# A change to a kernel

A Trainium2 kernel in raw Bass. Each change is traced through the code before it is run; then its result is given, and at the end why.

## The inputs

From the reference program:

~~~python
kernel_name = 'mk_lm_tower_d1_tok_ids512_r4_3669be'
~~~

The reference program's inputs, by name, type and shape:

~~~text
x: int32 [8, 512]
L0_tok_emb_weight: float32 [125, 128]
L0_tok_conv_weight: float32 [128, 1, 2]
L0_attn_init_states: float32 [4, 64]
L0_attn_A: float32 [64, 64]
L0_attn_B: float32 [128, 256]
L0_attn_C: float32 [256, 128]
L0_attn_D: float32 [128, 128]
L0_ffn_ln_g: float32 [128]
L0_ffn_ln_b: float32 [128]
L0_ffn_attn_w: float32 [128, 128]
L0_ffn_attn_b: float32 [128]
L0_ffn_gate_w: float32 [8, 128]
L0_ffn_fc1_w: float32 [8, 512, 128]
L0_ffn_fc1_b: float32 [8, 512]
L0_ffn_fc2_w: float32 [8, 128, 512]
L0_ffn_fc2_b: float32 [8, 128]
L0_ffn_next_w: float32 [128, 128]
L0_ffn_next_b: float32 [128]
~~~

## The kernel

This version passes the check below. Parts that the changes do not touch are left out, as marked.

~~~python
from contextlib import ExitStack
import concourse.bass as bass
import numpy as np
from concourse import mybir
ALU = mybir.AluOpType
ACT = mybir.ActivationFunctionType
AX = mybir.AxisListType
F32 = mybir.dt.float32
BF16 = mybir.dt.bfloat16
F32R = mybir.dt.float32r
I32 = mybir.dt.int32
P = 128
NB = 8
L = 512
T = 16
NCH = L // T
NG = 2
GB = NB // NG
VOC = 125
NH, DH = 4, 64
NP = NH * DH // P
CH = 128
NE, HID = 8, 512
HC = HID // P
TQ = P // NCH
NQ = T // TQ
EXT = T + 1
HALF = L // 2
QMAX = 127.0
EPS = 1e-5
ROUND = 12582912.0
E2 = float(np.exp(np.float32(2.0)))
NS = 2
LEVELS = NCH.bit_length() - 1
HID_SLOTS = 4
CORR_SLOTS = 4
DVE_ROUND = NB - 2
HT_SLOTS = 4
LAG = 4
PA_COLS = dict(a=P, at=P, b=NP * P, init=NP, ln_g=1, ln_b=1, attn_b=1, next_b=1,
               fc1_b=NE * HC, fc2_b=NE)
PC_COLS = dict(ident=P, iota=1, swap=P)
PB_COLS = dict(nw=CH, c=NP * CH, d=CH, attn=CH)
def spans(cols):
    out, at = {}, 0
    for name, n in cols.items():
        out[name] = slice(at, at + n)
        at += n
    return out, at
PA, PA_N = spans(PA_COLS)
PB, PB_N = spans(PB_COLS)
PC, PC_N = spans(PC_COLS)
def build(nc, ids, emb, conv, pack_a, pack_b, pack_c, fc1, fc2, out):
    with ExitStack() as ctx:
        def sb(name, shape, dt=F32):
            return ctx.enter_context(nc.sbuf_tensor(name, shape, dt))
        def sem(name):
            return ctx.enter_context(nc.semaphore(name))
# ... lines 59 to 63 left out
        with ExitStack() as embedding:
            def sb_embedding(name, shape, dt=F32):
                return embedding.enter_context(nc.sbuf_tensor(name, shape, dt))
# ... lines 67 to 78 left out
        neg_half = sb("neg_half", [P, 2 * NQ])
# ... lines 80 to 92 left out
        with ExitStack() as scan_only:
            def sb_scan(name, shape):
                return scan_only.enter_context(nc.sbuf_tensor(name, shape, F32))
# ... lines 96 to 103 left out
        attn_m = sb("attn_m", [P, CH])
        attn_c = sb("attn_c", [P, 1])
        out_c = sb("out_c", [P, NE])
        X = sb("X", [P, NG, NP * GB, T, NCH])
        corr = sb("corr", [P, CORR_SLOTS, NP * GB, NCH])
        E = sb("E", [P, NG, NP * GB, NCH])
        amax = sb("amax", [P, 2, NP, T])
        peak = sb("peak", [P, NP, T])
        rcp = sb("rcp", [P, NP, T])
        st2 = sb("st2", [P, 2, NQ, 6])
        mv2 = sb("mv2", [P, NB, NQ, 2])
        spread2 = sb("spread2", [P, 2, 2, NQ])
        rstd2 = sb("rstd2", [P, NB, 2, NQ])
        ratio2 = sb("ratio2", [P, 2, 2, NQ])
        shift2 = sb("shift2", [P, 2, NQ])
        with ExitStack() as early:
            def sb_early(name, shape, dt=F32):
                return early.enter_context(nc.sbuf_tensor(name, shape, dt))
            fc2_w = sb_early("fc2_w", [P, NE * HID])
            fc1_w = sb_early("fc1_w", [P, NE * HID])
            ids_i = sb_early("ids_i", [NB, L], I32)
# ... lines 125 to 130 left out
        hT = sb("hT", [P, HT_SLOTS, L])
        xa = sb("xa", [P, NQ * CH])
        xaT_p = [sb(f"xaT_p{s}", [P, 2, 2, HALF], F32R) for s in range(NS)]
        bank = [ctx.enter_context(nc.psum_tensor(f"bank{n}", [P, 512], F32)) for n in range(8)]
# ... lines 135 to 138 left out
        v2_ready, ld_conv = sem("v2_ready"), sem("ld_conv")
# ... lines 140 to 148 left out
        u_t_done, uT_ready = sem("u_t_done"), sem("uT_ready")
        prep_done, prep_ready = sem("prep_done"), sem("prep_ready")
        step_done, x_ready = [sem(f"step_done{g}") for g in range(NG)], [sem(f"x_ready{g}") for g in range(NG)]
        fused_done, fused_ready, corr_ready = sem("fused_done"), sem("fused_ready"), sem("corr_ready")
        init_ready, ends_ready = sem("init_ready"), [sem(f"ends_ready{g}") for g in range(NG)]
        ks_done, ks_ready = [sem(f"ks_done{g}") for g in range(NG)], [sem(f"ks_ready{g}") for g in range(NG)]
        p2_done, x2_ready = [sem(f"p2_done{g}") for g in range(NG)], [sem(f"x2_ready{g}") for g in range(NG)]
        ks_copied, full_ready = sem("ks_copied"), sem("full_ready")
        amax_ready, swap_done, peak_ready, xh_ready = (
            sem("amax_ready"), sem("swap_done"), sem("peak_ready"), sem("xh_ready"))
        y_done, h2_ready, st2_ready, mv2_ready = sem("y_done"), sem("h2_ready"), sem("st2_ready"), sem("mv2_ready")
        rstd2_ready, ratio2_ready, xs_ready = sem("rstd2_ready"), sem("ratio2_ready"), sem("xs_ready")
        centre_ready = sem("centre_ready")
        h_t_done, hT_ready, attn_done, xa_ready = (
            sem("h_t_done"), sem("hT_ready"), sem("attn_done"), sem("xa_ready"))
        xa_t_done, xaT_ready = sem("xa_t_done"), sem("xaT_ready")
        fc1_done, hid_ready, o_done, gel_ready = sem("fc1_done"), sem("hid_ready"), sem("o_done"), sem("gel_ready")
        hid_lo_dve, last_hi_act, late_res_ready = sem("hid_lo_dve"), sem("last_hi_act"), sem("late_res_ready")
        fc1_split, fused_lo_ready, xaT_lo_ready, hid_lo_ready = (
            sem("fc1_split"), sem("fused_lo_ready"), sem("xaT_lo_ready"), sem("hid_lo_ready"))
        res_ready, last_res_ready = sem("res_ready"), sem("last_res_ready")
        stored = [sem("stored0"), sem("stored1")]
        def powers(n0, n1):
            return pw[:, n0:n1 + 1, :].rearrange("p n m -> p (n m)")
# ... lines 173 to 188 left out
        N_POW = len(prep)
        N_PREP = N_POW + 1
        PARTS = ((0, 0), (1, 0), (0, 1))
        def step_of(n):
            return pw[:, T, :] if n == 0 else pk[:, n, :]
        def ks_src(g, lv):
            return E[:, g, :, 0:NCH - 2 ** lv]
        def ks_dst(g, lv):
            return E[:, g, :, 2 ** lv:NCH]
        def ks_bank(g, lv):
            n = NP * GB * (NCH - 2 ** lv)
            return bank[(2, 6)[g]][:, 0:n].rearrange("p (a k) -> p a k", a=NP * GB)
        def x_step(g, i):
            return X[:, g, :, i, :]
        def expert(b, half):
            return (2 * b + half) % NE
        G0_STEPS = (0, 0, 0, 0, 0, 1, 2, 3, 4, 6)
        U_DVE = (2, 2, 2, 2, 2, 4, 4, 4)
        PREP_ROUND = ((1, 0), (1, 0), (1, 0), (1, 1), (1, 1), (1, 2), (1, 1), (1, 1), (1, 1), (1, 0))
        FUSE_STEPS = (6, 7, 8, 9, 12, 13, 14, 15)
        FUSED_FRONT = len(FUSE_STEPS) * NP // HC
        WITH_SECOND = 8
        PLAN = (
# ... lines 212 to 216 left out
        def embed_round_steps(b):
            return range(sum(G0_STEPS[:b]), sum(G0_STEPS[:b + 1]))
        assert sum(map(sum, PREP_ROUND)) == N_POW
        def prep_tasks(b, after):
            first = sum(map(sum, PREP_ROUND[:b])) + (PREP_ROUND[b][0] if after else 0)
            return range(first, first + PREP_ROUND[b][after])
        def numbered(plan):
            done, out = dict(step=LEVELS + WITH_SECOND, doubling=0, fuse=FUSED_FRONT, second=0), []
            for names in plan:
                place = []
                for name in names:
                    place.append((name, done[name]))
                    done[name] += 1
                out.append(place)
            assert done == dict(step=T, doubling=LEVELS, fuse=NE, second=T)
            return out
        plan = numbered(PLAN)
        def scan_work(j, n):
            return plan[8 * (j + 3) + n]
        P2_BANKS = ((4, 5, 0, 1), (6, 7))
        def fuse_bank(e):
            return bank[(0 if e < FUSED_FRONT else 4) + e % 2]
        def second_bank(g, i):
            return bank[P2_BANKS[g][i % len(P2_BANKS[g])]][:, 0:NP * GB * NCH]
        def out_bank(b, half):
            if b == NB - 1:
                return bank[half]
            return bank[0 if b == NB - 3 else 7]
        LAST = 8 * (NB - 1)
        def wait_high(engine, part):
            k = part - LAST
            if k < 0:
                engine.wait_ge(hid_ready, part + 1)
            elif k % 2 == 0:
                engine.wait_ge(last_hi_act, k // 2 + 1)
            else:
                engine.wait_ge(hid_ready, LAST + k // 2 + 1)
        def wait_low(engine, part):
            k = part - 8 * DVE_ROUND
            if k < 0:
                engine.wait_ge(hid_lo_ready, part + 1)
            elif part >= LAST:
                engine.wait_ge(hid_lo_dve, (LAST - 8 * DVE_ROUND) // 2 + part - LAST + 1)
            elif k % 2 == 0:
                engine.wait_ge(hid_lo_ready, 8 * DVE_ROUND + k // 2 + 1)
            else:
                engine.wait_ge(hid_lo_dve, k // 2 + 1)
        with nc.Block() as block:
            @block.sync
            def _(sp):
                sp.dma_start(emb_w[:], emb).then_inc(ld_emb, 16)
                sp.dma_start(ids_i[:], ids).then_inc(ld_ids, 16)
                sp.dma_start(pa[:], pack_a).then_inc(ld_pa, 16)
                sp.dma_start(pw[:, 1, :], pack_a[:, PA["a"]]).then_inc(ld_pa, 16)
                sp.dma_start(pb[:], pack_b).then_inc(ld_pb, 16)
                sp.dma_start(fc2_w[:].rearrange("p (e m) -> p e m", e=NE), fc2).then_inc(ld_fc2, 16)
                sp.dma_start(fc1_w[:], fc1).then_inc(ld_fc1, 16)
                for b in range(NB - 1):
                    if b < NB - 2:
                        sp.wait_ge(res_ready, b + 1)
                    else:
                        sp.wait_ge(late_res_ready, 1)
                    sp.dma_start(out[b], res[:, b % 2, :]).then_inc(stored[b % 2], 16)
                for half in range(2):
                    b, s = NB - 1, slice(half * HALF, (half + 1) * HALF)
                    sp.wait_ge(last_res_ready, half + 1)
                    sp.dma_start(out[b][:, s], res[:, b % 2, s]).then_inc(stored[b % 2], 16)
                sp.wait_ge(stored[0], 16 * (NB // 2))
                sp.wait_ge(stored[1], 16 * (NB // 2 + 1))
            @block.gpsimd
            def _(pool):
                nc.gpsimd.memset(ones1[:], 1.0).then_inc(pool_const, 1)
                nc.gpsimd.memset(neg_half[:], -0.5).then_inc(pool_const, 1)
                nc.gpsimd.memset(ids_b[:], 0.0).then_inc(pool_const, 1)
                nc.gpsimd.memset(onehot[:, :, 0:1], 0.0).then_inc(pool_const, 1)
                link = [0]
                def chained(ins):
                    link[0] += 1
                    ins.then_inc(pool_link, 1)
                    pool.wait_ge(pool_link, link[0])
                pool.wait_ge(pool_const, 4)
                pool.wait_ge(ld_pc, 16)
                nc.gpsimd.tensor_copy(ident_b[:], ident).then_inc(ids_ready, 1)
                pool.wait_ge(ld_ids, 16)
                nc.gpsimd.tensor_copy(ids_b[0:NB, :], ids_i[:]).then_inc(ids_ready, 1)
                pool.wait_ge(ld_pa, 32)
                for g in range(NG):
                    for a in range(NP):
                        nc.gpsimd.tensor_copy(E[:, g, a * GB:(a + 1) * GB, 0],
                                              pa[:, PA["init"]][:, a:a + 1].broadcast_to([P, GB])).then_inc(init_ready, 1)
                for b in range(NB):
                    pool.wait_ge(mv1_ready, b + 1)
                    r = rstd1[:, b, :]
                    chained(nc.gpsimd.tensor_scalar(tmp1[:, 0, :], mv1[:, b, :, 1], EPS, None, ALU.add))
                    chained(nc.gpsimd.tensor_tensor(r, tmp1[:, 0, :], neg_half[:, 0:NQ], ALU.pow))
                    chained(nc.gpsimd.tensor_tensor(tmp1[:, 1, :], mv1[:, b, :, 0], r, ALU.mult))
                    nc.gpsimd.tensor_scalar(shift1[:, b, :], tmp1[:, 1, :], -1.0, None, ALU.mult).then_inc(rstd1_ready, 1)
                for e in range(NE):
                    if e == 0:
                        pool.wait_ge(ld_fc1, 16)
                    s = slice(e * HID, (e + 1) * HID)
                    chained(nc.gpsimd.tensor_copy(fc1_p[0][:, s], fc1_w[:, s]))
                    nc.gpsimd.tensor_tensor(fc1_p[1][:, s], fc1_w[:, s], fc1_p[0][:, s].bitcast(F32),
                                            ALU.subtract).then_inc(fc1_split, 1)
                for j in range(-3, NB):
                    for n in range(8):
                        if 0 <= j < DVE_ROUND or (DVE_ROUND <= j < NB - 1 and n % 2 == 0):
                            m, (half, c) = 8 * j + n, divmod(n, HC)
                            pool.wait_ge(hid_ready, m + 1)
                            if j >= 1:
                                pool.wait_ge(o_done, 2 * (j - 1) + half + 1)
                            nc.gpsimd.tensor_tensor(hid_p[1][:, half, c, :], hid_f[:, m % HID_SLOTS, :],
                                                    hid_p[0][:, half, c, :].bitcast(F32),
                                                    ALU.subtract).then_inc(hid_lo_ready, 1)
                        if j < 0:
                            for what, i in scan_work(j, n):
                                if what == "doubling":
                                    pool.wait_ge(ks_copied, i + 1)
                                    nc.gpsimd.tensor_tensor(ks_dst(1, i), ks_dst(1, i), corr[:, i % 2, :, 2 ** i:NCH],
                                                            ALU.add).then_inc(ks_ready[1], 1)
                                if what == "second":
                                    pool.wait_ge(corr_ready, i + 1)
                                    nc.gpsimd.tensor_tensor(x_step(1, i), x_step(1, i), corr[:, i % CORR_SLOTS],
                                                            ALU.add).then_inc(x2_ready[1], 1)
                        if n == 5 and 1 <= j < NB - 1:
                            o = j - 1
                            pool.wait_ge(gel_ready, o + 1)
                            pool.wait_ge(hT_ready, o + 1)
                            if o >= 2:
                                pool.wait_ge(stored[o % 2], 16 * (o // 2))
                            view = "p (s i k) -> p s i k"
                            nc.gpsimd.tensor_tensor(
                                res[:, o % 2, :].rearrange(view, s=2, i=T), gel[:, o % 2, :].rearrange(view, s=2, i=T),
                                hT[:, o % HT_SLOTS, :].rearrange("p (i s k) -> p s i k", s=2, i=T),
                                ALU.add).then_inc(res_ready, 1)
                        b = j + 2
                        if n == 3 and 0 <= b < NB:
                            pool.wait_ge(v2_ready, b + 1)
                            nc.gpsimd.tensor_tensor(rstd2[:, b, :, :].rearrange("p s q -> p (s q)"),
                                                    spread2[:, b % 2, :, :].rearrange("p s q -> p (s q)"), neg_half[:],
                                                    ALU.pow).then_inc(rstd2_ready, 1)
                            pool.wait_ge(rstd2_ready, b + 1)
                            if b >= 2:
                                pool.wait_ge(xa_ready, b - 1)
                            r0, r1, part = rstd2[:, b, 0, :], rstd2[:, b, 1, :], ratio2[:, b % 2]
                            nc.gpsimd.tensor_tensor(shift2[:, b % 2], mv2[:, b, :, 0], r0, ALU.mult)
                            chained(nc.gpsimd.tensor_tensor(part[:, 1, :], spread2[:, b % 2, 1, :], r1, ALU.mult))
                            nc.gpsimd.tensor_tensor(part[:, 0, :], part[:, 1, :], r0, ALU.mult).then_inc(ratio2_ready, 1)
            @block.scalar
            def _(act):
                act.dma_start(pc[:], pack_c).then_inc(ld_pc, 16)
                act.dma_start(conv_w[:], conv).then_inc(ld_conv, 16)
                act.wait_ge(pool_const, 1)
                nc.scalar.activation(warm[:], ones1[0:1, 0:1], ACT.Gelu)
                def copy_out_prep(t):
                    act.wait_ge(prep_done, t + 1)
                    src = bank[4 + t % 2]
                    if t < N_POW:
                        dst = prep[t][0]
                        nc.scalar.activation(dst, src[:, 0:dst.shape[1]], ACT.Copy).then_inc(prep_ready, 1)
                    else:
                        nc.scalar.activation(attn_m[:], src[:, P:P + CH], ACT.Copy)
                        nc.scalar.activation(attn_c[:], src[:, 0:1], ACT.Identity, bias=pa[:, PA["attn_b"]])
                        nc.scalar.activation(out_c[:], src[:, 1:1 + NE], ACT.Identity,
                                             bias=pa[:, PA["next_b"]]).then_inc(prep_ready, 1)
                def copy_fused(e):
                    act.wait_ge(fused_done, e + 1)
                    nc.scalar.activation(out_p[0][:, e, :], fuse_bank(e)[:], ACT.Copy).then_inc(fused_ready, 1)
                def copy_step(g, i):
                    for a in range(NP):
                        act.wait_ge(step_done[g], NP * i + a + 1)
                        src = bank[6 + a][:, 0:GB * NCH].rearrange("p (b k) -> p b k", k=NCH)
                        s = slice(a * GB, (a + 1) * GB)
                        nc.scalar.activation(X[:, g, s, i, :], src, ACT.Copy).then_inc(x_ready[g], 1)
                        if i == T - 1:
                            nc.scalar.activation(E[:, g, s, 1:NCH], src[:, :, 0:NCH - 1],
                                                 ACT.Copy).then_inc(ends_ready[g], 1)
                act.wait_ge(ld_pa, 32)
                for b in range(NB + 2):
                    if b < NB:
                        act.wait_ge(gat_done, b + 1)
                        if b == 0:
                            act.wait_ge(tab_ready, 1)
                        nc.scalar.activation(h[:, b, :], bank[2][:], ACT.Relu, scale=scale_h[:]).then_inc(h_ready, 1)
                    for t in prep_tasks(b, 0):
                        copy_out_prep(t)
                    if b >= 2:
                        act.wait_ge(u_t_done, b - 1)
                        nc.scalar.activation(uT[:, b - 2, :, :].rearrange("p i k -> p (i k)"), bank[3][:],
                                             ACT.Copy).then_inc(uT_ready, 1)
                    for t in prep_tasks(b, 1):
                        copy_out_prep(t)
                    if 1 <= b <= NB and U_DVE[b - 1] < NQ:
                        act.wait_ge(rstd1_ready, b)
                        if b == 1:
                            act.wait_ge(h_ready, 1)
                        if b >= 3:
                            act.wait_ge(u_t_done, b - 2)
                        for q in range(U_DVE[b - 1], NQ):
                            s = slice(q * CH, (q + 1) * CH)
# ... lines 417 to 426 left out
                def gelu_out(j):
# ... lines 428 to 430 left out
                    if j >= 2:
                        act.wait_ge(res_ready, j - 1)
                    for half in range(2):
                        if last_batch:
                            act.wait_ge(o_done, 2 * j + half + 1)
                        e = expert(j, half)
                        s = slice(half * HALF, (half + 1) * HALF)
# ... lines 438 to 441 left out
                for j in range(-3, NB):
                    for n in range(8):
                        if j < 0:
                            for what, i in scan_work(j, n):
                                if what == "step":
                                    copy_step(1, i)
                                if what == "second":
                                    act.wait_ge(p2_done[1], i + 1)
                                    if i == 0:
                                        act.wait_ge(ks_ready[1], LEVELS)
                                    if i >= CORR_SLOTS:
                                        act.wait_ge(x2_ready[1], i + 1 - CORR_SLOTS)
                                    nc.scalar.activation(corr[:, i % CORR_SLOTS], second_bank(1, i).rearrange(
                                        "p (a k) -> p a k", k=NCH), ACT.Copy).then_inc(corr_ready, 1)
                                if what == "fuse":
                                    copy_fused(i)
                                if what == "doubling":
                                    act.wait_ge(ks_done[1], i + 1)
                                    if i >= 2:
                                        act.wait_ge(ks_ready[1], i - 1)
                                    nc.scalar.activation(corr[:, i % 2, :, 2 ** i:NCH], ks_bank(1, i),
                                                         ACT.Copy).then_inc(ks_copied, 1)
                        if n == LAG - 1 and j >= 1:
                            gelu_out(j - 1)
                        if j >= 0:
                            m, (half, c) = 8 * j + n, divmod(n, HC)
                            act.wait_ge(fc1_done, m + 1)
                            if m >= HID_SLOTS:
                                wait_low(act, m - HID_SLOTS)
                            if j >= 1:
                                act.wait_ge(o_done, 2 * (j - 1) + half + 1)
                            e = expert(j, half)
                            bias = pa[:, PA["fc1_b"]][:, e * HC + c:e * HC + c + 1]
                            src = bank[5 + n % 2][:, 0:HALF]
                            full = nc.scalar.activation(hid_f[:, m % HID_SLOTS, :], src, ACT.Gelu, bias=bias)
                            if j < DVE_ROUND:
                                nc.scalar.activation(hid_p[0][:, half, c, :], src, ACT.Gelu,
                                                     bias=bias).then_inc(hid_ready, 1)
                            else:
                                full.then_inc(full_ready, 1)
                            if j == NB - 1 and n % 2 == 0:
                                nc.scalar.activation(hid_p[0][:, half, c, :], src, ACT.Gelu,
                                                     bias=bias).then_inc(last_hi_act, 1)
                        b = j + 1
                        if n == 1 and 0 <= b < NB:
                            act.wait_ge(xa_t_done, b + 1)
                            if b >= 2:
                                act.wait_ge(fc1_done, 8 * (b - 1))
                            nc.scalar.activation(
                                xaT_p[0][:, b % 2, :, :].rearrange("p s (i k) -> p s i k", i=T),
                                bank[3][:].rearrange("p (i s k) -> p s i k", i=T, s=2),
                                ACT.Identity, bias=attn_c[:]).then_inc(xaT_ready, 1)
                        b = j + 2
                        if n == 3 and 0 <= b < NB:
                            act.wait_ge(h_t_done, b + 1)
                            if b >= HT_SLOTS:
                                act.wait_ge(res_ready, b + 1 - HT_SLOTS)
                            nc.scalar.activation(hT[:, b % HT_SLOTS, :], bank[4][:], ACT.Copy).then_inc(hT_ready, 1)
                gelu_out(NB - 1)
            @block.vector
            def _(dve):
                link = [0]
                def chained(ins):
                    link[0] += 1
                    ins.then_inc(dve_link, 1)
                    dve.wait_ge(dve_link, link[0])
                dve.wait_ge(ld_emb, 16)
                nc.vector.tensor_reduce(amax_e[:], emb_w[:], AX.X, ALU.max,
                                        apply_absolute_value=True).then_inc(amax_e_ready, 1)
                dve.wait_ge(ld_conv, 16)
                chained(nc.vector.tensor_reduce(amax_c[:], conv_w[:], AX.X, ALU.max, apply_absolute_value=True))
# ... lines 513 to 515 left out
                nc.vector.tensor_scalar(taps[:, 0:2 * CH], taps[:, 0:2 * CH], -ROUND, None,
                                        ALU.add).then_inc(taps_ready, 1)
                dve.wait_ge(amax_t_done, 1)
                chained(nc.vector.tensor_reduce(amax_all[:], bank[6][:, 0:VOC], AX.X, ALU.max))
# ... lines 520 to 529 left out
                nc.vector.tensor_tensor(scale_h[:], scale_e[:], bank[7][:, 2 * CH:2 * CH + 1], ALU.mult)
                nc.vector.tensor_tensor(tab[:, 1], prod[:], tab[:, 0], ALU.subtract).then_inc(tab_ready, 1)
                def one_hot(b):
                    dve.wait_ge(idb_done, b + 1)
                    if b >= 2:
                        dve.wait_ge(gat_done, b - 1)
                    src = bank[b % 2][0:VOC, :]
                    nc.vector.tensor_scalar(onehot[:, b % 2, NCH:], src, float(VOC - 1), pc[0:VOC, PC["iota"]],
                                            ALU.min, ALU.is_equal)
                    nc.vector.tensor_scalar(onehot[:, b % 2, 1:NCH], src[:, L - NCH:L - 1], float(VOC - 1),
                                            pc[0:VOC, PC["iota"]], ALU.min, ALU.is_equal).then_inc(oh_ready, 1)
                def statistics(b, st, st_ready, mv, mv_ready):
                    for q in range(NQ):
                        last = nc.vector.bn_stats(st[:, b % 2, q, :], h[:, b, q * CH:(q + 1) * CH])
                    last.then_inc(st_ready, 1)
                    dve.wait_ge(st_ready, b + 1)
                    for q in range(NQ):
                        last = nc.vector.bn_aggr(mv[:, b, q, :], st[:, b % 2, q, :])
                    last.then_inc(mv_ready, 1)
# ... lines 549 to 570 left out
                nc.vector.tensor_scalar(attn_g[:], pb[:, PB["attn"]], pa[:, PA["ln_g"]], None,
                                        ALU.mult).then_inc(attn_g_ready, 1)
                dve.wait_ge(ld_pc, 16)
                nc.vector.tensor_scalar(centre[:], ident, -1.0 / CH, None, ALU.add).then_inc(centre_ready, 1)
                def ks_add(lv):
                    dve.wait_ge(ks_done[0], lv + 1)
                    nc.vector.tensor_tensor(ks_dst(0, lv), ks_dst(0, lv), ks_bank(0, lv), ALU.add).then_inc(ks_ready[0], 1)
                def p2_add(i):
                    dve.wait_ge(p2_done[0], i + 1)
                    src = second_bank(0, i).rearrange("p (a k) -> p a k", k=NCH)
                    nc.vector.tensor_tensor(x_step(0, i), x_step(0, i), src, ALU.add).then_inc(x2_ready[0], 1)
                def fused_lo(e):
                    dve.wait_ge(fused_ready, e + 1)
                    nc.vector.tensor_tensor(out_p[1][:, e, :], fuse_bank(e)[:], out_p[0][:, e, :].bitcast(F32),
                                            ALU.subtract).then_inc(fused_lo_ready, 1)
                dve.wait_ge(gat_done, NB)
                dve.wait_ge(rstd1_ready, NB)
# ... lines 588 to 596 left out
                def scan_part(j, places):
                    for n in places:
                        for what, i in scan_work(j, n):
                            if what == "fuse":
                                fused_lo(i)
                def high_parts(j, places):
                    if DVE_ROUND <= j < NB:
                        for n in places:
                            half, c = divmod(n, HC)
                            m = 8 * j + n
                            dve.wait_ge(full_ready, m + 1 - 8 * DVE_ROUND)
                            dve.wait_ge(o_done, 2 * (j - 1) + half + 1)
                            if j < NB - 1 or n % 2 == 1:
                                nc.vector.tensor_copy(hid_p[0][:, half, c, :],
                                                      hid_f[:, m % HID_SLOTS, :]).then_inc(hid_ready, 1)
                            if j == NB - 1 or n % 2 == 1:
                                wait_high(dve, m)
                                nc.vector.tensor_tensor(hid_p[1][:, half, c, :], hid_f[:, m % HID_SLOTS, :],
                                                        hid_p[0][:, half, c, :].bitcast(F32),
                                                        ALU.subtract).then_inc(hid_lo_dve, 1)
                for j in range(-3, NB + 1):
                    b = j + 1
                    if 0 <= b < NB:
                        dve.wait_ge(attn_done, b + 1)
                        dve.wait_ge(ratio2_ready, b + 1)
                        if b >= 1:
                            dve.wait_ge(xa_t_done, b)
                        for q in range(NQ):
                            s = slice(q * CH, (q + 1) * CH)
                            last = nc.vector.scalar_tensor_tensor(
                                out=bank[4][:, s], in0=h[:, b, s], scalar=ratio2[:, b % 2, 0, q:q + 1],
                                in1=bank[4][:, s], op0=ALU.mult, op1=ALU.add)
                        last.then_inc(xs_ready, 1)
                        dve.wait_ge(xs_ready, b + 1)
                        for q in range(NQ):
                            s = slice(q * CH, (q + 1) * CH)
                            last = nc.vector.tensor_scalar(xa[:, s], bank[4][:, s], rstd2[:, b, 1, q:q + 1],
                                                           shift2[:, b % 2, q:q + 1], ALU.mult, ALU.subtract)
                        last.then_inc(xa_ready, 1)
                    if j < 0:
                        scan_part(j, [0])
                    b = j + 3
                    if b < NB:
                        g, bb = divmod(b, GB)
                        dve.wait_ge(x2_ready[g], T)
                        if b >= 2:
                            dve.wait_ge(swap_done, b - 1)
                        for a in range(NP):
                            last = nc.vector.tensor_reduce(amax[:, b % 2, a, :], X[:, g, a * GB + bb, :, :], AX.X, ALU.max,
                                                           apply_absolute_value=True, apply_transpose=True)
                        last.then_inc(amax_ready, 1)
                    if j < 0:
                        scan_part(j, [1])
                    high_parts(j, range(0, 2))
                    b = j + 1
                    if 0 <= b < NB:
                        dve.wait_ge(xaT_ready, b + 1)
                        if b >= 2:
                            dve.wait_ge(fc1_done, 8 * (b - 1))
                        for half in range(2):
                            view = "p (i k) -> p i k"
                            last = nc.vector.scalar_tensor_tensor(
                                out=xaT_p[1][:, b % 2, half, :].rearrange(view, i=T),
                                in0=bank[3][:].rearrange("p (i s k) -> p s i k", i=T, s=2)[:, half],
                                scalar=attn_c[:],
                                in1=xaT_p[0][:, b % 2, half, :].bitcast(F32).rearrange(view, i=T),
                                op0=ALU.add, op1=ALU.subtract)
                        last.then_inc(xaT_lo_ready, 1)
                    b = j + 2
                    if 0 <= b < NB:
                        dve.wait_ge(y_done, b + 1)
                        nc.vector.tensor_tensor(h[:, b, :], h[:, b, :], bank[2][:], ALU.add).then_inc(h2_ready, 1)
                        dve.wait_ge(h2_ready, b + 1)
                        statistics(b, st2, st2_ready, mv2, mv2_ready)
                        if b >= 2:
                            dve.wait_ge(ratio2_ready, b - 1)
                        dve.wait_ge(mv2_ready, b + 1)
                        v, t = mv2[:, b, :, 1], spread2[:, b % 2]
                        nc.vector.tensor_scalar(t[:, 0, :], v, EPS, None, ALU.add)
                        nc.vector.tensor_scalar(t[:, 1, :], v, 1.0 + EPS, EPS * EPS, ALU.mult,
                                                ALU.add).then_inc(v2_ready, 1)
                    if j < 0:
                        scan_part(j, [2])
                    high_parts(j, range(2, 4))
                    b = j + 3
                    if b < NB:
                        g, bb = divmod(b, GB)
                        if b == 0:
                            dve.wait_ge(fc1_split, NE)
                        dve.wait_ge(amax_ready, b + 1)
# ... lines 687 to 695 left out
                        if b >= 2:
                            dve.wait_ge(y_done, b - 1)
                        for a in range(NP):
                            nc.vector.scalar_tensor_tensor(
                                out=xh[:, b % 2, a, :], in0=X[:, g, a * GB + bb, :, :].rearrange("p i k -> p (i k)"),
                                scalar=E2, in1=bank[a][:], op0=ALU.mult, op1=ALU.mult).then_inc(xh_ready, 1)
                    if j < 0:
                        scan_part(j, [3, 4, 5])
                    high_parts(j, range(4, 6))
                    if j == NB:
# ... lines 706 to 710 left out
                        for n, s in enumerate([slice(0, 1), slice(1, 2)]):
# ... lines 712 to 714 left out
                            nc.vector.tensor_tensor(
                                res[:, o % 2, :].rearrange(view, s=2, i=T)[:, s],
                                gel[:, o % 2, :].rearrange(view, s=2, i=T)[:, s],
                                hT[:, o % HT_SLOTS, :].rearrange("p (i s k) -> p s i k", s=2, i=T)[:, s],
                                ALU.add).then_inc(last_res_ready, 1)
                    if j == NB - 1:
                        o = j - 1
# ... lines 722 to 725 left out
                        nc.vector.tensor_tensor(
                            res[:, o % 2, :].rearrange(view, s=2, i=T), gel[:, o % 2, :].rearrange(view, s=2, i=T),
                            hT[:, o % HT_SLOTS, :].rearrange("p (i s k) -> p s i k", s=2, i=T),
                            ALU.add).then_inc(late_res_ready, 1)
                    if j < 0:
                        scan_part(j, [6, 7])
                    high_parts(j, range(6, 8))
            @block.tensor
            def _(pe):
# ... lines 735 to 766 left out
                def fuse(e):
                    for c in range(HC):
                        fuse_piece(e, c)
                def spread_ids(b):
                    if b >= 2:
                        pe.wait_ge(oh_ready, b - 1)
                    mm(bank[b % 2][0:VOC, :], ident_b[:, b:b + 1].broadcast_to([P, VOC]), ids_b[:], start=True,
                       stop=True).then_inc(idb_done, 1)
                def gather(b):
                    pe.wait_ge(oh_ready, b + 1)
                    if b >= 1:
                        pe.wait_ge(h_ready, b)
                    for q in range(NQ):
                        for n, (tap, part) in enumerate([(0, 0), (0, 1), (1, 0), (1, 1)]):
                            at = (q * TQ + tap) * NCH
                            last = mm(bank[2][:, q * CH:(q + 1) * CH], onehot[:, b % 2, at:at + P], tab[:, part, tap, :],
                                      start=(n == 0), stop=(n == 3))
                    last.then_inc(gat_done, 1)
                def transpose_u(b):
                    pe.wait_ge(u_ready, b + 1)
                    pe.wait_ge(u_act_ready, sum(n < NQ for n in U_DVE[:b + 1]))
                    if b >= 1:
                        pe.wait_ge(uT_ready, b)
                    for q in range(NQ):
                        s = slice(q * CH, (q + 1) * CH)
                        last = nc.tensor.transpose(bank[3][:, s], u[:, b % 2, s], ident)
                    last.then_inc(u_t_done, 1)
# ... lines 794 to 810 left out
                def ks_step(g, lv):
                    if lv == 0:
                        pe.wait_ge(init_ready, NG * NP)
                        pe.wait_ge(ends_ready[g], NP)
                        pe.wait_ge(prep_ready, N_POW)
                        pe.wait_ge(h_ready, NB)
                    else:
                        pe.wait_ge(ks_ready[g], lv)
                    mm(ks_bank(g, lv), step_of(lv), ks_src(g, lv), start=True, stop=True).then_inc(ks_done[g], 1)
                def second_pass(g, i):
                    if i == 0:
                        pe.wait_ge(ks_ready[g], LEVELS)
                        pe.wait_ge(prep_ready, N_PREP)
                        pe.wait_ge(fused_lo_ready, FUSED_FRONT)
                        pe.wait_ge(ends_ready[g], NP)
                    if i >= len(P2_BANKS[g]):
                        pe.wait_ge((x2_ready[0], corr_ready)[g], i + 1 - len(P2_BANKS[g]))
                    mm(second_bank(g, i), a1 if i == 0 else pw[:, i + 1, :],
                       E[:, g, :, :].rearrange("p a k -> p (a k)"), start=True, stop=True).then_inc(p2_done[g], 1)
# ... lines 830 to 863 left out
                def swap_quadrants(b):
                    pe.wait_ge(amax_ready, b + 1)
                    if b == 0:
                        pe.wait_ge(x2_ready[0], T)
                    else:
                        pe.wait_ge(xh_ready, NP * b)
                    mm(bank_sw, pc[:, PC["swap"]], amax[:, b % 2].rearrange("p a i -> p (a i)"), start=True,
                       stop=True).then_inc(swap_done, 1)
                def mixer_out(b, q):
                    if q == 0:
                        pe.wait_ge(xh_ready, 2 * b + 2)
                        pe.wait_ge(ks_ready[0], LEVELS)
                        if b >= 1:
                            pe.wait_ge(h2_ready, b)
                    dst = bank[2][:, q * CH:(q + 1) * CH]
                    mm(dst, uT[:, b, q * TQ:(q + 1) * TQ, :].rearrange("p i k -> p (i k)"), pb[:, PB["d"]],
# ... lines 880 to 882 left out
                                  start=False, stop=(a == NP - 1))
                    if q == NQ - 1:
                        last.then_inc(y_done, 1)
                def transpose_h(b):
                    pe.wait_ge(h2_ready, b + 1)
                    if b == 0:
                        pe.wait_ge(fused_lo_ready, NE - 1)
                    else:
                        pe.wait_ge(xa_ready, b)
                    for q in range(NQ):
                        s = slice(q * CH, (q + 1) * CH)
                        last = nc.tensor.transpose(bank[4][:, s], h[:, b, s], ident)
                    last.then_inc(h_t_done, 1)
                def attn(b):
                    pe.wait_ge(hT_ready, b + 1)
                    for q in range(NQ):
                        s = slice(q * CH, (q + 1) * CH)
                        last = mm(bank[4][:, s], hT[:, b % HT_SLOTS, s], attn_m[:], start=True, stop=True)
                    last.then_inc(attn_done, 1)
                def transpose_xa(b):
                    pe.wait_ge(xa_ready, b + 1)
                    if b == 0:
                        pe.wait_ge(uT_ready, NB)
                    else:
                        pe.wait_ge(xaT_lo_ready, b)
                    for q in range(NQ):
                        s = slice(q * CH, (q + 1) * CH)
                        last = nc.tensor.transpose(bank[3][:, s], xa[:, s], ident)
                    last.then_inc(xa_t_done, 1)
                def fc1_part(b, n):
                    half, c = divmod(n, HC)
# ... lines 914 to 927 left out
                    for k, (w, m) in enumerate(PARTS):
                        if n == 0 and m == 1:
                            pe.wait_ge(xaT_lo_ready, b + 1)
                        last = mm(bank[5 + n % 2][:, 0:HALF], fc1_p[w][:, e * HID + c * P:e * HID + (c + 1) * P],
                                  xaT_p[m][:, b % 2, half, :], start=(k == 0), stop=(k == len(PARTS) - 1))
                    last.then_inc(fc1_done, 1)
                def out_part(part):
                    b, n = divmod(part, 8)
                    half, c = divmod(n, HC)
                    e = expert(b, half)
                    if n == 0:
# ... lines 939 to 942 left out
                        elif b >= 1:
                            pe.wait_ge(gel_ready, b)
                    wait_high(pe, part)
                    for k, (w, m) in enumerate(PARTS):
                        if m == 1:
                            wait_low(pe, part)
                        last = mm(out_bank(b, half)[:, half * HALF:(half + 1) * HALF], out_p[w][:, e, c * CH:(c + 1) * CH],
                                  hid_p[m][:, half, c, :], start=(c == 0 and k == 0),
# ... lines 951 to 992 left out
def kernel(x, L0_tok_emb_weight, L0_tok_conv_weight, L0_attn_init_states, L0_attn_A, L0_attn_B, L0_attn_C,
# ... lines 994 to 1000 left out
    def diag(a):
        out = np.zeros((P, P), a.dtype)
        out[:DH, :DH] = a
        out[DH:, DH:] = a
        return out
    A = f(L0_attn_A)
# ... lines 1007 to 1026 left out
    args = {n: nc.dram_tensor(f"in_{n}", a.shape, mybir.dt.from_np(a.dtype), kind="ExternalInput").ap()
            for n, a in arrays.items()}
    out = nc.dram_tensor("out", (NB, P, L), F32, kind="ExternalOutput").ap()
# ... lines 1030 to 1034 left out
~~~

## The check

Each version is built for the chip and then run in the instruction-level simulator with its race detector on. The run must end, and the outputs must be finite and agree with the reference within bounds. A version can fail by a data race, a semaphore race, a deadlock, NaN or inf, wrong values, a read of memory that it has not written, or a refusal by the build. The simulator fills memory that was never written with NaN and refuses most reads of bytes that still belong to an earlier tile.

## Change 1, to the kernel above

~~~diff
--- before.py
+++ after.py
@@ -37,6 +37,8 @@
 DVE_ROUND = NB - 2
 HT_SLOTS = 4
 LAG = 4
+XA_ACT = (0, 1)
+XA_ORDER = XA_ACT + (2, 3)
 PA_COLS = dict(a=P, at=P, b=NP * P, init=NP, ln_g=1, ln_b=1, attn_b=1, next_b=1,
                fc1_b=NE * HC, fc2_b=NE)
 PC_COLS = dict(ident=P, iota=1, swap=P)
@@ -112,7 +114,7 @@
         rcp = sb("rcp", [P, NP, T])
         st2 = sb("st2", [P, 2, NQ, 6])
         mv2 = sb("mv2", [P, NB, NQ, 2])
-        spread2 = sb("spread2", [P, 2, 2, NQ])
+        spread2 = sb("spread2", [P, 2, 3, NQ])
         rstd2 = sb("rstd2", [P, NB, 2, NQ])
         ratio2 = sb("ratio2", [P, 2, 2, NQ])
         shift2 = sb("shift2", [P, 2, NQ])
@@ -158,6 +160,7 @@
             sem("amax_ready"), sem("swap_done"), sem("peak_ready"), sem("xh_ready"))
         y_done, h2_ready, st2_ready, mv2_ready = sem("y_done"), sem("h2_ready"), sem("st2_ready"), sem("mv2_ready")
         rstd2_ready, ratio2_ready, xs_ready = sem("rstd2_ready"), sem("ratio2_ready"), sem("xs_ready")
+        shift2_ready, xs_act_ready, xa_act_ready = sem("shift2_ready"), sem("xs_act_ready"), sem("xa_act_ready")
         centre_ready = sem("centre_ready")
         h_t_done, hT_ready, attn_done, xa_ready = (
             sem("h_t_done"), sem("hT_ready"), sem("attn_done"), sem("xa_ready"))
@@ -320,6 +323,21 @@
                                             ALU.subtract).then_inc(fc1_split, 1)
                 for j in range(-3, NB):
                     for n in range(8):
+                        b = j + 2
+                        if n == 3 and 0 <= b < NB:
+                            pool.wait_ge(v2_ready, b + 1)
+                            nc.gpsimd.tensor_tensor(rstd2[:, b, :, :].rearrange("p s q -> p (s q)"),
+                                                    spread2[:, b % 2, 0:2, :].rearrange("p s q -> p (s q)"), neg_half[:],
+                                                    ALU.pow).then_inc(rstd2_ready, 1)
+                            pool.wait_ge(rstd2_ready, b + 1)
+                            if b >= 2:
+                                pool.wait_ge(xa_ready, b - 1)
+                                pool.wait_ge(xa_act_ready, b - 1)
+                            r0, r1, part = rstd2[:, b, 0, :], rstd2[:, b, 1, :], ratio2[:, b % 2]
+                            chained(nc.gpsimd.tensor_tensor(part[:, 1, :], spread2[:, b % 2, 1, :], r1, ALU.mult))
+                            nc.gpsimd.tensor_tensor(part[:, 0, :], part[:, 1, :], r0, ALU.mult).then_inc(ratio2_ready, 1)
+                            nc.gpsimd.tensor_tensor(shift2[:, b % 2], spread2[:, b % 2, 2, :], r0,
+                                                    ALU.mult).then_inc(shift2_ready, 1)
                         if 0 <= j < DVE_ROUND or (DVE_ROUND <= j < NB - 1 and n % 2 == 0):
                             m, (half, c) = 8 * j + n, divmod(n, HC)
                             pool.wait_ge(hid_ready, m + 1)
@@ -349,19 +367,6 @@
                                 res[:, o % 2, :].rearrange(view, s=2, i=T), gel[:, o % 2, :].rearrange(view, s=2, i=T),
                                 hT[:, o % HT_SLOTS, :].rearrange("p (i s k) -> p s i k", s=2, i=T),
                                 ALU.add).then_inc(res_ready, 1)
-                        b = j + 2
-                        if n == 3 and 0 <= b < NB:
-                            pool.wait_ge(v2_ready, b + 1)
-                            nc.gpsimd.tensor_tensor(rstd2[:, b, :, :].rearrange("p s q -> p (s q)"),
-                                                    spread2[:, b % 2, :, :].rearrange("p s q -> p (s q)"), neg_half[:],
-                                                    ALU.pow).then_inc(rstd2_ready, 1)
-                            pool.wait_ge(rstd2_ready, b + 1)
-                            if b >= 2:
-                                pool.wait_ge(xa_ready, b - 1)
-                            r0, r1, part = rstd2[:, b, 0, :], rstd2[:, b, 1, :], ratio2[:, b % 2]
-                            nc.gpsimd.tensor_tensor(shift2[:, b % 2], mv2[:, b, :, 0], r0, ALU.mult)
-                            chained(nc.gpsimd.tensor_tensor(part[:, 1, :], spread2[:, b % 2, 1, :], r1, ALU.mult))
-                            nc.gpsimd.tensor_tensor(part[:, 0, :], part[:, 1, :], r0, ALU.mult).then_inc(ratio2_ready, 1)
             @block.scalar
             def _(act):
                 act.dma_start(pc[:], pack_c).then_inc(ld_pc, 16)
@@ -483,6 +488,16 @@
                                 nc.scalar.activation(hid_p[0][:, half, c, :], src, ACT.Gelu,
                                                      bias=bias).then_inc(last_hi_act, 1)
                         b = j + 1
+                        if n == 0 and 0 <= b < NB:
+                            act.wait_ge(shift2_ready, b + 1)
+                            act.wait_ge(xs_act_ready, len(XA_ACT) * (b + 1))
+                            if b >= 1:
+                                act.wait_ge(xa_t_done, b)
+                            for q in XA_ACT:
+                                s = slice(q * CH, (q + 1) * CH)
+                                last = nc.scalar.activation(xa[:, s], bank[4][:, s], ACT.Identity,
+                                                            scale=rstd2[:, b, 1, q:q + 1], bias=shift2[:, b % 2, q:q + 1])
+                            last.then_inc(xa_act_ready, 1)
                         if n == 1 and 0 <= b < NB:
                             act.wait_ge(xa_t_done, b + 1)
                             if b >= 2:
@@ -621,17 +636,18 @@
                         dve.wait_ge(ratio2_ready, b + 1)
                         if b >= 1:
                             dve.wait_ge(xa_t_done, b)
-                        for q in range(NQ):
+                        for q in XA_ORDER:
                             s = slice(q * CH, (q + 1) * CH)
-                            last = nc.vector.scalar_tensor_tensor(
+                            nc.vector.scalar_tensor_tensor(
                                 out=bank[4][:, s], in0=h[:, b, s], scalar=ratio2[:, b % 2, 0, q:q + 1],
-                                in1=bank[4][:, s], op0=ALU.mult, op1=ALU.add)
-                        last.then_inc(xs_ready, 1)
-                        dve.wait_ge(xs_ready, b + 1)
-                        for q in range(NQ):
+                                in1=bank[4][:, s], op0=ALU.mult, op1=ALU.add).then_inc(
+                                    xs_act_ready if q in XA_ACT else xs_ready, 1)
+                        dve.wait_ge(shift2_ready, b + 1)
+                        dve.wait_ge(xs_ready, (NQ - len(XA_ACT)) * (b + 1))
+                        for q in XA_ORDER[len(XA_ACT):]:
                             s = slice(q * CH, (q + 1) * CH)
                             last = nc.vector.tensor_scalar(xa[:, s], bank[4][:, s], rstd2[:, b, 1, q:q + 1],
-                                                           shift2[:, b % 2, q:q + 1], ALU.mult, ALU.subtract)
+                                                           shift2[:, b % 2, q:q + 1], ALU.mult, ALU.add)
                         last.then_inc(xa_ready, 1)
                     if j < 0:
                         scan_part(j, [0])
@@ -648,6 +664,20 @@
                     if j < 0:
                         scan_part(j, [1])
                     high_parts(j, range(0, 2))
+                    b = j + 2
+                    if 0 <= b < NB:
+                        dve.wait_ge(y_done, b + 1)
+                        nc.vector.tensor_tensor(h[:, b, :], h[:, b, :], bank[2][:], ALU.add).then_inc(h2_ready, 1)
+                        dve.wait_ge(h2_ready, b + 1)
+                        statistics(b, st2, st2_ready, mv2, mv2_ready)
+                        if b >= 2:
+                            dve.wait_ge(shift2_ready, b - 1)
+                        dve.wait_ge(mv2_ready, b + 1)
+                        v, t = mv2[:, b, :, 1], spread2[:, b % 2]
+                        nc.vector.tensor_scalar(t[:, 2, :], mv2[:, b, :, 0], -1.0, None, ALU.mult)
+                        nc.vector.tensor_scalar(t[:, 0, :], v, EPS, None, ALU.add)
+                        nc.vector.tensor_scalar(t[:, 1, :], v, 1.0 + EPS, EPS * EPS, ALU.mult,
+                                                ALU.add).then_inc(v2_ready, 1)
                     b = j + 1
                     if 0 <= b < NB:
                         dve.wait_ge(xaT_ready, b + 1)
@@ -662,19 +692,6 @@
                                 in1=xaT_p[0][:, b % 2, half, :].bitcast(F32).rearrange(view, i=T),
                                 op0=ALU.add, op1=ALU.subtract)
                         last.then_inc(xaT_lo_ready, 1)
-                    b = j + 2
-                    if 0 <= b < NB:
-                        dve.wait_ge(y_done, b + 1)
-                        nc.vector.tensor_tensor(h[:, b, :], h[:, b, :], bank[2][:], ALU.add).then_inc(h2_ready, 1)
-                        dve.wait_ge(h2_ready, b + 1)
-                        statistics(b, st2, st2_ready, mv2, mv2_ready)
-                        if b >= 2:
-                            dve.wait_ge(ratio2_ready, b - 1)
-                        dve.wait_ge(mv2_ready, b + 1)
-                        v, t = mv2[:, b, :, 1], spread2[:, b % 2]
-                        nc.vector.tensor_scalar(t[:, 0, :], v, EPS, None, ALU.add)
-                        nc.vector.tensor_scalar(t[:, 1, :], v, 1.0 + EPS, EPS * EPS, ALU.mult,
-                                                ALU.add).then_inc(v2_ready, 1)
                     if j < 0:
                         scan_part(j, [2])
                     high_parts(j, range(2, 4))
@@ -889,6 +906,7 @@
                         pe.wait_ge(fused_lo_ready, NE - 1)
                     else:
                         pe.wait_ge(xa_ready, b)
+                        pe.wait_ge(xa_act_ready, b)
                     for q in range(NQ):
                         s = slice(q * CH, (q + 1) * CH)
                         last = nc.tensor.transpose(bank[4][:, s], h[:, b, s], ident)
@@ -901,6 +919,7 @@
                     last.then_inc(attn_done, 1)
                 def transpose_xa(b):
                     pe.wait_ge(xa_ready, b + 1)
+                    pe.wait_ge(xa_act_ready, b + 1)
                     if b == 0:
                         pe.wait_ge(uT_ready, NB)
                     else:
~~~

### Trace

1. The hunks in order.
- Constants: `XA_ACT = (0, 1)`, `XA_ORDER = (0, 1, 2, 3)`.
- `spread2` grows from `[P, 2, 2, NQ]` to `[P, 2, 3, NQ]`.
- Three semaphores are added: `shift2_ready`, `xs_act_ready`, `xa_act_ready`.
- Pool: the rstd2/ratio2/shift2 block moves to the top of slot n = 3. `shift2` is built last, from `spread2[:, b % 2, 2, :]`.
- Scalar: at n = 0, quarters 0 and 1 of `xa` come from `bank[4]`.
- Vector: the four adds signal separately; only quarters 2 and 3 of `xa` stay here, with `ALU.add`.
- Vector: the h2/statistics block moves ahead of the xaT_lo block, and row 2 of `spread2` is added.
- Tensor: `transpose_h` and `transpose_xa` also wait on `xa_act_ready`.

2. Space, shapes and operands. NQ is T // TQ = 16 // 4 = 4, so `spread2` goes from 64 to 96 bytes per partition; a space sum is unnecessary. `spread2[:, b % 2, 0:2, :]` flattens to 8 columns, matching `neg_half` and `rstd2[:, b]`. The scalar instruction takes [P, 1] scale and bias operands, PSUM input and SBUF output, all of which the Trainium skill allows for ScalarE. No Pool instruction touches PSUM. Operands are legal.

3. Is the arithmetic the same? Previously `xa = bank4 * r1 - mean * r0`. Row 2 now holds `mean * -1.0`, so `shift2 = -mean * r0`, and both `ALU.mult, ALU.add` and `scale*in + bias` give the old value. The sign closes.

4. Who writes row 2 before Pool reads it? Vector writes `t[:, 2, :]` after `dve.wait_ge(mv2_ready, b + 1)`, ahead of the row 1 instruction that increments `v2_ready`. Pool waits `v2_ready >= b + 1`. For b = 2, slot 0 is rewritten after `shift2_ready >= 1`, the last Pool reader of batch 0. The earlier row 1 reader is chained and the pow was waited for. The slots close.

5. Reuse of `ratio2` and `shift2`. Pool at b = 2 waits `xa_ready >= 1` and `xa_act_ready >= 1`. Scalar's own `xa` instructions follow `xs_act_ready >= 2`, so the q = 0, 1 adds are finished; `xs_ready >= 2` precedes Vector's half. Both readers of batch 0 are therefore covered. `rstd2` has one slot per batch and is complete before `shift2_ready`.

6. Semaphore counts. Per batch `xs_act_ready` gains 2 and `xs_ready` gains 2. The waits are 2, 4, ..., 16 on each, equal to `len(XA_ACT) * (b + 1)` and `(NQ - 2) * (b + 1)`. All increments come from one engine. Batch b + 1 cannot start adding until `xa_t_done >= b + 1`, and `transpose_xa(b)` waits `xa_act_ready >= b + 1`. No wait can be met by a later batch's increments.

7. Can Scalar's n = 0 block hang? At j = -1, b = 0 it needs `shift2_ready >= 1`, made by Pool at j = -2, n = 3, and `xs_act_ready >= 2` from Vector at the start of j = -1, which needs `attn_done` and `ratio2_ready`. At j = 2, b = 3 it stands after gelu n = 0 and before gelu n = 1. A cycle would need the tensor queue to place `attn(3)` behind a part that needs gelu n = 1. The tensor ordering is in left-out lines 951 to 992, so this cannot be fully closed. At j = 7, b = 8 the block is skipped. No printed line shows a cycle.

8. Can the moved Pool and Vector blocks hang? Pool at n = 3 now waits `v2_ready` before the low half of part n = 3. Scalar part n = 7 needs that low half through `wait_low(act, m - HID_SLOTS)`. But Scalar at n = 3 already waits `h_t_done` for the same batch, which needs `h2_ready`, hence `y_done`; so `y_done` must come before Scalar's n = 4. Vector now waits `y_done` for j + 2 before producing xaT_lo for j + 1. The printed consumers of that are `transpose_xa(j + 2)` and `fc1_part(j + 1, 0)`; `mixer_out(j + 2)` waits `xh_ready` and `h2_ready`, not it. No cycle is visible.

9. WAR on `xa` and on `bank[4]` across batches. Scalar waits `xa_t_done >= b` and Vector keeps the same wait. `transpose_h(b)` waits both `xa_ready` and `xa_act_ready`, so Tensor cannot overwrite `bank[4]` while either reader remains. `transpose_xa` waits for both halves of `xa`. These close.

10. `bank[4]` within one batch. Are Scalar's reads ordered against Vector's other accesses of that bank? `bank[4]` is `[P, 512]` F32, exactly one 2 KiB bank; quarter q covers bytes 512q to 512q + 511. Vector issues adds q = 0, 1, 2, 3, each reading and writing `bank[4][:, s]` on all 128 partitions. After q = 1, `xs_act_ready` is 2(b + 1), which satisfies `act.wait_ge(xs_act_ready, len(XA_ACT) * (b + 1))`. For b = 0 that is 2, while q = 2 and q = 3 are still to run.

11. Does another wait hold Scalar back? `act.wait_ge(shift2_ready, b + 1)` is on Pool, which needs nothing from q = 2 or 3. `act.wait_ge(xa_t_done, b)` is about the previous batch. Neither does Vector wait for `xa_act_ready` before q = 2, q = 3 or its own `tensor_scalar` reads. So Scalar reads bytes 0 to 1023 while Vector may be writing bytes 1024 to 2047 of the same bank, in all four quadrants. The bytes are disjoint, but the Trainium skill's PSUM page says ScalarE and VectorE on one bank and quadrant at once collide, disjoint columns included, and that the hardware does not arbitrate. Its rule is to guard by bank and quadrant, not by address. The old code had only Vector on `bank[4]` from `attn_done` to `xa_ready`.

12. Does the rest of the printed kernel keep banks to one engine? The xaT pair on `bank[3]` goes Scalar, then `xaT_ready`, then Vector; `fused_lo` follows `fused_ready`; the last batch's output uses `bank[half]`, one bank per half, which lets the halves overlap. This new pair has no such separation. The suspicion stands, for every b from 0 to 7.

13. Forecast: values, counts and buffer reuse close, and the hang questions show no cycle in printed lines. What remains is Scalar's read of quarters 0 and 1 of `bank[4]` unordered with Vector's accesses of quarters 2 and 3. It would first be met at b = 0, as a PSUM bank conflict. The remaining doubt is whether the detector judges by bank or by bytes; by bytes alone the version would pass.

Verdict before the run: it fails with a data race (chance of passing: 37 in 100).

### Result

The version failed with a data race.

~~~text
PsumBankConflict: PSUM bank conflict (core 0): Activation READ(bank4) and the earlier DVE WRITE(bank4) both use PSUM bank 4, partitions 0-31, and nothing orders them: the earlier instruction is DVE instruction #183 and engine Activation is only synchronized with DVE instructions through #181.
Prior Instruction I-1468 : DVE TensorScalarPtr out=[dt.float32@bank4_set+384:[[512, 128], [1, 128]]] in=[dt.float32@h_set+384:[[4096, 128], [1, 128]], dt.float32@ratio2_set+3:[[16, 128], [1, 1]], dt.float32@bank4_set+384:[[512, 128], [1, 128]]] op0=AluOpType.mult reverse0=False op1=AluOpType.add reverse1=False apply_transpose=False is_tensor_scalar_addr=False is_scalar_tensor_tensor=True is_tensor_tensor_scan=False negate_second_output=False  update:S[xs_ready]++1
Current Instruction I-733 : ACT Activation wait:S[xs_act_ready]>=2 out=[dt.float32@xa_set:[[512, 128], [1, 128]]] in=[dt.float32@bank4_set:[[512, 128], [1, 128]], dt.float32@shift2_set:[[8, 128], [1, 1]], dt.float32@rstd2_set+4:[[64, 128], [1, 1]], 0] func=ActivationFunctionType.Identity 
~~~

## Trying a fix

Steps 10 and 11 found it: I-733 reads `bank4` after `xs_act_ready` reaches 2 (DVE #181), unordered with DVE #183, I-1468, the q = 3 add at offset 384. Putting Scalar's two sums in `xa` takes Scalar off the bank and keeps the split.

~~~diff
--- before.py
+++ after.py
@@ -496,5 +496,5 @@
                             for q in XA_ACT:
                                 s = slice(q * CH, (q + 1) * CH)
-                                last = nc.scalar.activation(xa[:, s], bank[4][:, s], ACT.Identity,
+                                last = nc.scalar.activation(xa[:, s], xa[:, s], ACT.Identity,
                                                             scale=rstd2[:, b, 1, q:q + 1], bias=shift2[:, b % 2, q:q + 1])
                             last.then_inc(xa_act_ready, 1)
@@ -640,5 +640,6 @@
                             s = slice(q * CH, (q + 1) * CH)
                             nc.vector.scalar_tensor_tensor(
-                                out=bank[4][:, s], in0=h[:, b, s], scalar=ratio2[:, b % 2, 0, q:q + 1],
+                                out=xa[:, s] if q in XA_ACT else bank[4][:, s],
+                                in0=h[:, b, s], scalar=ratio2[:, b % 2, 0, q:q + 1],
                                 in1=bank[4][:, s], op0=ALU.mult, op1=ALU.add).then_inc(
                                     xs_act_ready if q in XA_ACT else xs_ready, 1)
~~~

Scalar now reads and rewrites quarters 0 and 1 of `xa` in SBUF, so only Vector uses `bank[4]` in that span. Vector's earlier write to `xa` stands behind `xa_t_done >= b`, and `transpose_xa` waits for `xa_act_ready`. No count or space total changes. The remaining risk is a hang or race hidden so far in the moved blocks against the left-out tensor order; passing is likely. Chance of passing: 83 in 100.

The patched version passed the check.

The run confirms that the split passes once Scalar reads its two sums from `xa` instead of `bank[4]`; the patched version was not run on a chip. The patch cures the fault: during the `xa` pass only Vector touches the bank, and Scalar may still work beside Vector's quarters 2 and 3. No wait is added and no part of the split is given up. The forecast's `xa_t_done >= b` wait exists only for b >= 1; batch 0 has no earlier `xa` reader.

## Why change 1 failed

The deciding rule is in the message and on the Trainium skill's PSUM page: two engines may not touch one bank and quadrant unordered, even in disjoint columns. In the original kernel Vector alone did both the add and the `xa` pass, so no second engine was on the bank in that span.

On hardware the run is harmed when the accesses overlap: the same page reports `PSUM_COLLISION` and mostly wrong data for colliding reads. That overlap was not run here.

The trace in hindsight. Steps 10 and 11 decided it and hold.

Step 9 is false as worded: "`transpose_h(b)` waits both `xa_ready` and `xa_act_ready`" holds only for b >= 1. At b = 0 it waits `fused_lo_ready >= 7` in their place, and no earlier `xa` pass has read `bank[4]` then, so its conclusion survives.

The result settles step 13's doubt between bank and bytes: the checker objected to disjoint columns. Steps 7 and 8 rested partly on unprinted tensor ordering. The patched version keeps the moved blocks and ends, so no deadlock arises from them there.

To carry over. When one engine's pass over a PSUM bank is split with a second engine, check that every access of the one engine to that bank and quadrant is ordered, by a wait on either side, against every access of the other, disjoint columns included; otherwise one engine's part needs another bank, another quadrant or a place in SBUF.
